# A change to a kernel

A Trainium2 kernel in raw Bass. Each change is traced through the code before it is run; then its result is given, and at the end why.

## The inputs

From the reference program:

~~~python
kernel_name = 'mk_gps_d2_gnn_r8_18c931'
~~~

The reference program's inputs, by name, type and shape:

~~~text
x: float32 [6250, 256]
src: int32 [100000]
dst: int32 [100000]
edge_weight: float32 [100000]
L0_gnn_W_l: float32 [256, 256]
L0_gnn_b_l: float32 [256]
L0_gnn_W_r: float32 [256, 256]
L0_gnn_b_r: float32 [256]
L0_gnn_att: float32 [8, 32]
L0_gnn_bias: float32 [256]
L0_mix_Wq: float32 [256, 256]
L0_mix_bq: float32 [256]
L0_mix_Wk: float32 [256, 256]
L0_mix_bk: float32 [256]
L0_mix_Wv: float32 [256, 256]
L0_mix_bv: float32 [256]
L0_mix_Wfc: float32 [256, 256]
L0_mix_bfc: float32 [256]
L0_ffn_Wg: float32 [256, 8]
L0_ffn_bg: float32 [8]
L0_ffn_W1: float32 [8, 256, 512]
L0_ffn_b1: float32 [8, 512]
L0_ffn_W2: float32 [8, 512, 256]
L0_ffn_b2: float32 [8, 256]
L1_gnn_W1: float32 [256, 64]
L1_gnn_b1: float32 [64]
L1_gnn_W2: float32 [64, 256]
L1_gnn_b2: float32 [256]
L1_mix_w_qkv: float32 [256, 768]
L1_mix_b_qkv: float32 [768]
L1_mix_kln_g: float32 [32]
L1_mix_kln_b: float32 [32]
L1_mix_vln_g: float32 [32]
L1_mix_vln_b: float32 [32]
L1_mix_w1: float32 [256, 256]
L1_mix_b1: float32 [256]
L1_mix_w2: float32 [256, 256]
L1_mix_b2: float32 [256]
L1_ffn_gate_w: float32 [256, 8]
L1_ffn_gate_b: float32 [8]
L1_ffn_w1: float32 [8, 256, 1024]
L1_ffn_b1: float32 [8, 1024]
L1_ffn_w2: float32 [8, 1024, 256]
L1_ffn_b2: float32 [8, 256]
~~~

## The kernel

This version passes the check below. Parts that the changes do not touch are left out, as marked.

~~~python
from contextlib import ExitStack
import numpy as np
import concourse.bass as bass
from concourse import mybir
ALU = mybir.AluOpType
ACT = mybir.ActivationFunctionType
AX = mybir.AxisListType
F32 = mybir.dt.float32
BF16 = mybir.dt.bfloat16
I32 = mybir.dt.int32
U32 = mybir.dt.uint32
P = 128
N = 6250
D = 256
E = 100000
H = 8
HC = D // H
KC = D // P
# ... lines 19 to 21 left out
NT = (E + P - 1) // P
EP = NT * P
GS = 8
NG = (NT + NB - 1 + GS - 1) // GS
NG += NG % 2
NS = NG * GS
# ... lines 28 to 32 left out
LW = D + H
AW = D + H + 2
CH = P // H
CS = NS // CH
CL = CS * P
MASKED = -1.0e30
EPS = 1e-5
SLOPE = 0.2
# ... lines 41 to 56 left out
    def did(self, ins):
        ins.then_inc(self.sem, 1)
        self.n += 1
# ... lines 60 to 68 left out
def pipeline(eng, count, unroll, *stages):
    stages = [(stage + (count,))[0:3] for stage in stages]
    most = max(lag for lag, _, _ in stages)
    def emit(k):
        for lag, work, n in stages:
            if 0 <= k - lag < n:
                work(k - lag, (k - lag) % unroll, (k - lag) // unroll)
    first = -(-most // unroll) + 1
    last = min(n for _, _, n in stages) // unroll
    if last - first < 2:
        first = last = 0
    for k in range(first * unroll):
        emit(k)
    if last > first:
        with eng.Fori(first, last) as i:
            for j in range(unroll):
                for lag, work, _ in stages:
                    work(i * unroll + (j - lag), (j - lag) % unroll, i + (j - lag) // unroll)
    for k in range(last * unroll, count + most):
        emit(k)
def at_least(k, n):
    return not isinstance(k, int) or k >= n
# ... lines 91 to 96 left out
def edge_steps(nc, m, a):
    with ExitStack() as ctx:
        def sb(name, shape, dt=F32):
            return ctx.enter_context(nc.sbuf_tensor("es_" + name, shape, dt))
        def ps(name):
            return ctx.enter_context(nc.psum_tensor("es_" + name, [P, 512], F32))
# ... lines 103 to 110 left out
        ones = sb("ones", [1, P])
# ... lines 112 to 145 left out
        with nc.Block() as block:
            @block.sync
            def _(sp):
# ... lines 149 to 152 left out
                sp.dma_start(m.src_p[0:E].rearrange("(a n) -> a n", a=16), a["src"].rearrange("(a n) -> a n", a=16)).then_inc(copied, 16)
# ... lines 154 to 172 left out
                sp.dma_start(m.btab, m.btab_d[0:NS].rearrange("(a n) -> a n", a=1)).then_inc(stored, 16)
                sp.dma_start(m.stab, m.stab_d[0:NS].rearrange("(a n) -> a n", a=1)).then_inc(stored, 16)
# ... lines 175 to 193 left out
            def _(pool):
                nc.gpsimd.memset(m.ident[:, :], 0.0).then_inc(identset, 1)
# ... lines 196 to 340 left out
def project_nodes(nc, m, a):
    with ExitStack() as ctx:
        def sb(name, shape, dt=F32):
            return ctx.enter_context(nc.sbuf_tensor("pn_" + name, shape, dt))
# ... lines 345 to 353 left out
        attc = sb("attc", [P, KC])
        attm = sb("attm", [P, KC, H])
        attl = sb("attl", [P, KC, H])
# ... lines 357 to 361 left out
        names = ("weights masked attset folded foldedback var std "
                 "xn_ready xn_free xt_made xt_ready xt_bank xt_used xtst0 xtst1 xl_made xr_made xl_back xr_back "
                 "xlst0 xlst1 gram_made onesset chain consts").split()
        s = {n: m.sem("pn_" + n) for n in names}
        xt_stored, xl_stored = [s["xtst0"], s["xtst1"]], [s["xlst0"], s["xlst1"]]
        with nc.Block() as block:
            @block.sync
            def _(sp):
# ... lines 370 to 372 left out
                for out, w in ((bl[:, 0:D], "L0_gnn_b_l"), (br[:, 0:D], "L0_gnn_b_r")):
                    sp.dma_start(out, a[w].partition_broadcast(P)).then_inc(s["weights"], 16)
                for out, w in ((bcol[:, 0, :], "L0_gnn_b_l"), (bcol[:, 1, :], "L0_gnn_b_r")):
                    sp.dma_start(out, a[w].rearrange("(c p) -> p c", p=P), allow_slow_non_contiguous=True).then_inc(s["weights"], 16)
                sp.dma_start(attc[:, :], a["L0_gnn_att"].rearrange("h c -> (h c)").rearrange("(c p) -> p c", p=P), allow_slow_non_contiguous=True).then_inc(s["weights"], 16)
# ... lines 378 to 390 left out
            def _(pool):
                nc.gpsimd.memset(attm[:, :, :], 1.0).then_inc(s["masked"], 1)
                pool.wait_ge(s["masked"], 1)
                nc.gpsimd.affine_select(out=attm[:, :, :], in_=attm[:, :, :], compare_op=ALU.is_ge, fill=0.0, base=0,
                                        pattern=[[P, KC], [-HC, H]], channel_multiplier=1).then_inc(s["masked"], 1)
                pool.wait_ge(s["masked"], 2)
                nc.gpsimd.affine_select(out=attm[:, :, :], in_=attm[:, :, :], compare_op=ALU.is_ge, fill=0.0, base=HC - 1,
                                        pattern=[[-P, KC], [HC, H]], channel_multiplier=-1).then_inc(s["masked"], 1)
            @block.vector
            def _(dve):
                c = Chain(dve, s["chain"])
# ... lines 402 to 410 stand in the diff
                                                      ALU.mult, ALU.add))
                c.sync()
                nc.vector.memset(m.ones[:, :], 1.0).then_inc(s["attset"], 1)
                dve.wait_ge(s["folded"], 1)
                for w, (wt, bt) in enumerate(((wl, bl), (wr, br))):
                    for q in range(KC):
                        c.did(nc.vector.tensor_copy(wt[:, q, D:LW], bank[w][:, H * q:H * q + H]))
                    c.did(nc.vector.tensor_copy(bt[:, D:LW], bank[w][:, H * KC:H * KC + H]))
                c.sync()
# ... lines 420 to 429 left out
                def evacuate(k, u, r):
# ... lines 431 to 433 left out
                    nc.vector.tensor_tensor(xls[:, u, :], xl_ps[u][:, 0:LW], bl[:, :], ALU.add).then_inc(s["xl_back"], 1)
                    dve.wait_ge(s["xr_made"], k + 1)
                    nc.vector.tensor_tensor(xr[:, bass.ds(k, 1), :].rearrange("p a d -> p (a d)"), xr_ps[u][:, 0:LW], br[:, :],
# ... lines 437 to 443 left out
            def _(act):
                finish_stats(None, act, 1, nc, m, st, None, s["var"], s["std"])
                def evacuate(k, u, r):
# ... lines 447 to 450 left out
                    nc.scalar.copy(xt[:, u, :], xt_ps[u][:, 0:D]).then_inc(s["xt_ready"], 1)
                pipeline(act, NB, 2, (0, evacuate))
            @block.tensor
            def _(pe):
                pe.wait_ge(s["attset"], 1)
                for w, wt in enumerate((wlt, wrt)):
                    for q in range(KC):
                        for h in range(KC):
                            nc.tensor.matmul(bank[w][:, H * q:H * q + H], wt[:, h, q * P:(q + 1) * P], attl[:, h, :],
                                             start=(h == 0), stop=(h == KC - 1))
                    for h in range(KC):
                        last = nc.tensor.matmul(bank[w][:, H * KC:H * KC + H], bwide[:, w, h, :], attl[:, h, :],
# ... lines 463 to 465 left out
                def turn(k, u, r):
                    pe.wait_ge(s["xn_ready"], k + 1)
                    if at_least(k, 2):
                        pe.wait_ge(s["xt_ready"], k - 1)
                    for q in range(KC):
                        last = nc.tensor.transpose(xt_ps[u][:, q * P:(q + 1) * P], xn[:, u, q * P:(q + 1) * P], m.ident[:, :])
                    last.then_inc(s["xt_made"], 1)
                def project(k, u, r):
                    pe.wait_ge(s["xt_ready"], k + 1)
                    for out, w, made, back in ((xl_ps[u], wl, "xl_made", "xl_back"), (xr_ps[u], wr, "xr_made", "xr_back")):
                        if at_least(k, 2):
                            pe.wait_ge(s[back], k - 1)
                        for q in range(KC):
                            last = nc.tensor.matmul(out[:, 0:LW], xt[:, u, q * P:(q + 1) * P], w[:, q, :],
# ... lines 480 to 486 left out
                                                start=first, stop=final)
                    last.then_inc(s["gram_made"], 1)
                pe.wait_ge(s["onesset"], 1)
                pipeline(pe, NB, 2, (0, turn), (0, gram), (1, project))
def score_edges(nc, m, a):
    with ExitStack() as ctx:
        def sb(name, shape, dt=F32):
            return ctx.enter_context(nc.sbuf_tensor("se_" + name, shape, dt))
        def ps(name, shape, dt=F32):
# ... lines 496 to 532 stand in the diff
                for c in range(CH):
                    sp.dma_start(key[c * H:(c + 1) * H, :], kd[c].partition_broadcast(H)).then_inc(s["keys"], 16)
                def store(h, u, r):
                    sp.wait_ge(landed[u], 16 * HS * (r + 1))
                    sp.dma_start(m.xj_d[bass.ds(h, 1)].rearrange("a p n -> (a p) n"),
                                 half_of(u).rearrange("p k d -> p (k d)")).then_inc(stored[u], 16)
                pipeline(sp, 2 * NG, 4, (0, store))
                sp.wait_ge(s["keys"], 16 * CH)
                for u in range(4):
# ... lines 542 to 557 stand in the diff
                        dve.wait_ge(landed[v // 2], 16 * HS * (r + 1))
                    if v % GP == 0:
# ... lines 560 to 581 stand in the diff
                    u, g, half = v // GP, 2 * r + v // GP, (v % GP) // 2
# ... lines 583 to 595 stand in the diff
                    if v % 2:
# ... lines 597 to 606 stand in the diff
                    g = 2 * r + v // GP
                    pe.wait_ge(s["oht_ready"], 2 * g + (v % GP) // 2 + 1)
                    if at_least(q, 2):
                        pe.wait_ge(s["z_ready"], q - 1)
                    blocks = blocks_of(nc, m, mybir.EngineType.PE, q * 2, 2)
                    for i in range(2):
# ... lines 613 to 640 stand in the diff
            return ctx.enter_context(nc.sbuf_tensor("ne_" + name, shape, dt))
        small, lnw, empty = sb("small", [P, NS]), sb("lnw", [P, NS]), sb("empty", [P, NS])
        cols = sb("cols", [P, 4])
        cki, carry = sb("cki", [P, 1]), sb("carry", [P, 2])
        rows = sb("rows", [1, 6, P])
        bank = [ctx.enter_context(nc.psum_tensor(f"ne_bank{i}", [P, 512], F32)) for i in range(4)]
        s = {n: m.sem("ne_" + n) for n in "w ln logw turned back cols rowps rows colps exps exped unturned done chain".split()}
        key, run = m.big1[:, 0:CL], m.big1[:, CL:2 * CL + 1]
        al, top = m.big0[:, 0:CL], m.big0[:, CL:2 * CL]
        exv = m.ex[:, :].rearrange("p (c j h) -> p c j h", c=CH, h=H)
        NQ4 = CS // 4
        assert CS % 4 == 0
        with nc.Block() as block:
            @block.vector
            def _(dve):
                c = Chain(dve, s["chain"])
                V = nc.vector
                w = m.w[:, 0:NS]
# ... lines 659 to 667 left out
                c.did(V.memset(run[:, CL:CL + 1], 0.0))
                c.did(V.tensor_tensor(run[:, 1:CL], key[:, 1:CL], key[:, 0:CL - 1], ALU.is_equal))
                c.sync()
                c.did(V.tensor_scalar(run[:, 1:CL], run[:, 1:CL], -1.0, -MASKED, ALU.add, ALU.mult))
# ... lines 672 to 676 left out
                V.tensor_tensor(top.rearrange("p (j c h) -> p c j h", c=CH, h=H), exv,
                                lnw[:, :].rearrange("p (c j) -> p c j", c=CH).unsqueeze(3).to_broadcast([P, CH, CS, H]),
# ... lines 679 to 694 left out
                for turn, (out, forward) in enumerate(((top, True), (key, False))):
                    scan(out, forward, MASKED)
                    V.tensor_copy(cols[:, 0:1], out[:, CL - 1:CL] if forward else out[:, 0:1]).then_inc(s["cols"], 1)
                    dve.wait_ge(s["rowps"], turn + 1)
# ... lines 699 to 721 left out
                    dve.wait_ge(s["colps"], turn + 1)
# ... lines 723 to 741 left out
            def _(pe):
# ... lines 743 to 749 left out
                for turn in range(2):
                    pe.wait_ge(s["cols"], turn + 1)
# ... lines 752 to 754 left out
                    pe.wait_ge(s["rows"], turn + 1)
                    nc.tensor.matmul(bank[1][:, 0:1], rows[:, 2, :], m.ones[0:1, 0:1], start=True, stop=True).then_inc(s["colps"], 1)
                for q in range(NQ4):
                    if q >= 4:
                        pe.wait_ge(s["done"], q - 3)
                    pe.wait_ge(s["exped"], min(4, (512 * (q + 1) * 4 - 1) // CL + 1))
# ... lines 761 to 764 left out
def aggregate_edges(nc, m, a):
    with ExitStack() as ctx:
        def sb(name, shape, dt=F32):
            return ctx.enter_context(nc.sbuf_tensor("ae_" + name, shape, dt))
        v = sb("v", [P, 4, GS, AW])
        oh = sb("oh", [P, 2, GS, P])
# ... lines 771 to 774 left out
        s = {n: m.sem("ae_" + n) for n in "in0 in1 in2 in3 oh_apart oh_ready low_ready high_ready ex_ready summed added zeroed".split()}
        landed = [s[f"in{u}"] for u in range(4)]
        LOW = 1
# ... lines 778 to 783 left out
        with nc.Block() as block:
            @block.sync
            def _(sp):
                sp.wait_ge(s["zeroed"], 1)
                def load(g, w, r):
                    if at_least(g, 4):
                        sp.wait_ge(s["summed"], GS * (g - 3))
                    for i in range(2):
                        sp.dma_start(v[:, w, i * GS // 2:(i + 1) * GS // 2, 0:LW],
                                     m.xj_d[bass.ds(2 * g + i, 1)].rearrange("a p (k d) -> (a p) k d", d=LW)).then_inc(landed[w], 16)
                pipeline(sp, NG, U, (0, load))
            @block.scalar
            def _(act):
                def weights(g, w, r):
                    act.wait_ge(landed[w], 32 * (r + 1))
                    nc.scalar.copy(v[:, w, :, D:LW], exps(g, 0, GS)).then_inc(s["ex_ready"], 1)
                def one_hot(g, w, r):
                    if at_least(g, 2):
                        act.wait_ge(s["summed"], GS * (g - 1))
                    for k in range(GS):
                        nc.scalar.activation(oh[:, w % 2, k, :], m.iota[:, :], ACT.Abs, bias=m.dl[:, bass.ds(g * GS + k, 1)],
                                             scale=-1.0).then_inc(s["oh_apart"], 1)
                    act.wait_ge(s["oh_apart"], GS * (g + 1))
                    nc.scalar.activation(oh[:, w % 2, :, :], oh[:, w % 2, :, :], ACT.Relu, bias=m.ones[:, 0:1], scale=-1.0)\
                        .then_inc(s["oh_ready"], 1)
                pipeline(act, NG, U, (0, one_hot), (0, weights))
            @block.gpsimd
            def _(pool):
                def scale_high(g, w, r):
                    pool.wait_ge(landed[w], 32 * (r + 1))
                    x, ex = scaled(w, g, LOW, GS)
                    nc.gpsimd.tensor_tensor(x, x, ex, ALU.mult).then_inc(s["high_ready"], 1)
                pipeline(pool, NG, U, (0, scale_high))
            @block.vector
            def _(dve):
                V = nc.vector
                V.memset(v[:, :, :, LW:AW], 1.0).then_inc(s["zeroed"], 1)
                def prepare(g, w, r):
                    dve.wait_ge(landed[w], 32 * (r + 1))
                    x, ex = scaled(w, g, 0, LOW)
                    V.tensor_tensor(x, x, ex, ALU.mult).then_inc(s["low_ready"], 1)
# ... lines 825 to 838 left out
                dve.wait_ge(s["added"], NS)
                V.tensor_tensor(acc[:, :, :], acc[:, :, :], acc1[:, :, :], ALU.add)
            @block.tensor
            def _(pe):
                def total(g, w, r):
                    pe.wait_ge(s["oh_ready"], g + 1)
                    pe.wait_ge(s["ex_ready"], g + 1)
                    pe.wait_ge(s["low_ready"], g + 1)
                    for k in range(GS):
                        if k == LOW:
                            pe.wait_ge(s["high_ready"], g + 1)
                        if at_least(g, 1):
                            pe.wait_ge(s["added"], GS * (g - 1) + k + 1)
                        nc.tensor.matmul(bank[k][:, 0:AW], oh[:, w % 2, k, :], v[:, w, k, :], start=True, stop=True)\
                            .then_inc(s["summed"], 1)
# ... lines 854 to 866 left out
def load_expert_weights0(act, m, a, loaded):
# ... lines 868 to 873 left out
    act.dma_start(m.b1_0.rearrange("p e f -> p (e f)"), a["L0_ffn_b1"].rearrange("e f -> (e f)").partition_broadcast(P)).then_inc(loaded, 16)
# ... lines 875 to 877 left out
def finish_attention(nc, m, a):
    with ExitStack() as ctx:
        def sb(name, shape, dt=F32):
            return ctx.enter_context(nc.sbuf_tensor("fa_" + name, shape, dt))
# ... lines 882 to 886 left out
        bias, bfc = sb("bias", [P, D]), sb("bfc", [P, D])
# ... lines 888 to 896 left out
        with nc.Block() as block:
            @block.sync
            def _(sp):
# ... lines 900 to 904 left out
                sp.dma_start(bias[:, :], a["L0_gnn_bias"].partition_broadcast(P)).then_inc(s["weights"], 16)
                sp.dma_start(bfc[:, :], a["L0_mix_bfc"].partition_broadcast(P)).then_inc(s["weights"], 16)
# ... lines 907 to 917 left out
            def _(pool):
# ... lines 919 to 928 left out
                def add_bias(k, u, r):
# ... lines 930 to 932 left out
                    nc.gpsimd.tensor_tensor(xb[:, u % 2, :], xs[:, u, :], bias[:, :], ALU.add).then_inc(s["xb_ready"], 1)
                pipeline(pool, NB, 4, (0, add_bias))
            @block.vector
            def _(dve):
                c = Chain(dve, s["chain"])
                V = nc.vector
                V.tensor_scalar(m.tmp0[:, :], m.acc[:, :, LW], 1.0, None, ALU.add).then_inc(s["sqrt_in"], 1)
# ... lines 940 to 970 left out
                V.tensor_tensor(bias[:, :], bias[:, :], bank[4][:, 0:D], ALU.add).then_inc(s["m0_back"], 1)
# ... lines 972 to 1050 left out
def route(nc, m, a, layer):
    with ExitStack() as ctx:
        def sb(name, shape, dt=F32):
            return ctx.enter_context(nc.sbuf_tensor(f"r{layer}_" + name, shape, dt))
# ... lines 1055 to 1077 left out
        with nc.Block() as block:
            @block.sync
            def _(sp):
                w, b = (("L0_ffn_Wg", "L0_ffn_bg"), ("L1_ffn_gate_w", "L1_ffn_gate_b"))[layer]
                sp.dma_start(wg[:, :, :], a[w].rearrange("(c p) n -> p c n", p=P)).then_inc(s["weights"], 16)
                sp.dma_start(bg[:, :], a[b].partition_broadcast(P)).then_inc(s["weights"], 16)
# ... lines 1084 to 1090 left out
            def _(pool):
# ... lines 1092 to 1106 left out
                def dispatch(g, u, r):
                    if at_least(g, 2):
                        pool.wait_ge(sent[u], 16 * 7 * pairs * r)
                    for e in range(pairs):
                        nc.gpsimd.tensor_copy(didx[:, u, e, :], m.slots[:, e, bass.ds(g * 7, 7)]).then_inc(s["indexed"], 1)
                    pool.wait_ge(s["d_ready"], 7 * g + 7)
                    pool.sem_inc(s["issued"], 1)
                    if layer == 1:
                        pool.wait_ge(s["r_ready"], 7 * g + 7)
                        pool.sem_inc(s["issued"], 1)
                        pool.wait_ge(s["t_ready"], 2 * (g + 1))
                        pool.sem_inc(s["issued"], 1)
                    pool.wait_ge(s["indexed"], pairs * (g + 1))
                    pool.sem_inc(s["issued"], 1)
# ... lines 1121 to 1238 left out
            def _(act):
# ... lines 1240 to 1246 left out
                def evacuate(k, u, r):
# ... lines 1248 to 1250 left out
                    nc.scalar.copy(xt[:, u, :], bank[u][:, 0:D]).then_inc(s["xt_ready"], 1)
# ... lines 1252 to 1262 left out
            def _(pe):
                def turn(k, u, r):
                    pe.wait_ge(s["xn_ready"], k + 1)
                    if at_least(k, 4):
                        pe.wait_ge(s["xt_ready"], k - 3)
                    for q in range(KC):
                        last = nc.tensor.transpose(bank[u][:, q * P:(q + 1) * P], xn[:, u, q * P:(q + 1) * P], m.ident[:, :])
                    last.then_inc(s["xt_made"], 1)
# ... lines 1271 to 1285 left out
def experts0(nc, m, a):
    with ExitStack() as ctx:
        def sb(name, shape, dt=F32):
            return ctx.enter_context(nc.sbuf_tensor("e0_" + name, shape, dt))
# ... lines 1290 to 1300 left out
        with nc.Block() as block:
# ... lines 1302 to 1363 left out
            def _(pe):
                def turn(j, u, r):
                    pe.wait_ge(x_in[u], 16 * (r + 1))
                    if at_least(j, 2):
                        pe.wait_ge(s["xt_ready"], j - 1)
                    for c in range(KC):
                        last = nc.tensor.transpose(xt_ps[u][:, c * P:(c + 1) * P], xs[:, u, c * P:(c + 1) * P], m.ident[:, :])
                    last.then_inc(s["xt_made"], 1)
# ... lines 1372 to 1403 left out
def combine_and_project(nc, m, a):
    with ExitStack() as ctx:
        def sb(name, shape, dt=F32):
            return ctx.enter_context(nc.sbuf_tensor("cp_" + name, shape, dt))
        G = 7
        NGR = NB // G
        idx = sb("idx", [P, 2, 2, G], U32)
# ... lines 1411 to 1419 left out
        with nc.Block() as block:
            @block.gpsimd
            def _(pool):
                def gather(g, u, r):
                    if at_least(g, 2):
                        pool.wait_ge(y_in[u], 16 * G * 2 * r)
                        pool.wait_ge(s["used"], g - 1)
                    for e in range(2):
                        nc.gpsimd.tensor_copy(idx[:, u, e, :], m.back[:, e, bass.ds(g * G, G)]).then_inc(s["indexed"], 1)
                    pool.wait_ge(s["indexed"], 2 * (g + 1))
                    pool.sem_inc(s["issued"], 1)
                    for i in range(G):
                        for e in range(2):
                            nc.gpsimd.indirect_dma_start(y[:, u, e, i, :], None, m.y0_d,
                                                         bass.IndirectOffsetOnAxis(ap=idx[:, u, e, i:i + 1], axis=0))\
                                .then_inc(y_in[u], 16)
# ... lines 1436 to 1449 left out
            def _(dve):
# ... lines 1451 to 1486 left out
                def scale(g, u, r):
# ... lines 1488 to 1494 left out
            def _(act):
                def finish(g, u, r):
                    act.wait_ge(s["var"], g + 1)
                    nc.scalar.activation(group(m.tmp1, g), group(m.tmp0, g), ACT.Sqrt).then_inc(s["std"], 1)
                    for i in range(G):
# ... lines 1500 to 1505 left out
                        nc.scalar.copy(xt[:, i, :], bank[i % 4][:, 0:D]).then_inc(s["xt_ready"], 1)
                pipeline(act, NGR, 2, (0, finish))
            @block.tensor
            def _(pe):
                def turn(g, i):
                    k = g * G + i
                    pe.wait_ge(s["xn_ready"], k + 1)
                    if at_least(g, 1) or i >= 3:
                        pe.wait_ge(s["xt_ready"], k - 2)
                    for q in range(KC):
                        last = nc.tensor.transpose(bank[i % 4][:, q * P:(q + 1) * P], xn[:, i, q * P:(q + 1) * P], m.ident[:, :])
                    last.then_inc(s["xt_made"], 1)
# ... lines 1518 to 1536 left out
def convolve(nc, m, a, which):
    with ExitStack() as ctx:
        def sb(name, shape, dt=F32):
            return ctx.enter_context(nc.sbuf_tensor(f"v{which}_" + name, shape, dt))
        NR = NG // 2
        rows = m.big0[:, 2 * NB * MH:2 * NB * MH + RING * MH].rearrange("p (r n) -> p r n", n=MH)
        oh = sb("oh", [P, 2, GS, P])
        xt = sb("xt", [P, D])
        bank = [ctx.enter_context(nc.psum_tensor(f"v{which}_bank{i}", [P, 512], F32)) for i in range(8)]
        s = {n: m.sem(f"v{which}_" + n) for n in "in0 in1 tiles_in oh_ready summed added started xt_in weights".split()}
        landed = [s["in0"], s["in1"]]
        iota = bank[3 + which][:, 0:P]
# ... lines 1549 to 1571 left out
        with nc.Block() as block:
            @block.gpsimd
            def _(pool):
                for g in range(TG):
                    if g >= 2:
                        pool.wait_ge(landed[g % 2], 16 * GS * (g // 2))
                        pool.sem_inc(s["tiles_in"], 1)
                    if g + NB // GS + 2 > RING // GS:
                        pool.wait_ge(s["summed"], g + NB // GS + 2 - RING // GS)
                    for t in range(g * GS, min((g + 1) * GS, NT)):
                        nc.gpsimd.indirect_dma_start(rows[:, t % RING, :], None, table,
                                                     bass.IndirectOffsetOnAxis(ap=m.srct[:, t:t + 1], axis=0)).then_inc(landed[g % 2], 16)
                for g in (TG - 2, TG - 1):
                    pool.wait_ge(landed[g % 2], 16 * (GS * (g // 2) + min(GS, NT - g * GS)))
                    pool.sem_inc(s["tiles_in"], 1)
            @block.sync
            def _(sp):
                if which == 0:
                    w = a["L1_mix_w_qkv"].rearrange("(c p) (h t d) -> c t p h d", p=P, h=H, t=3)
                    b = a["L1_mix_b_qkv"].rearrange("(h t d) -> t h d", h=H, t=3)
                    for t in range(2):
                        for c in range(KC):
                            sp.dma_start(wkv[:, c, t, :, :], w[c, 1 + t]).then_inc(s["weights"], 16)
                        sp.dma_start(bkv[:, t, :, :], b[1 + t].partition_broadcast(P)).then_inc(s["weights"], 16)
                    sp.dma_start(b1row[:, :], a["L1_gnn_b1"].partition_broadcast(P)).then_inc(s["weights"], 16)
                else:
# ... lines 1598 to 1612 left out
                    sp.dma_start(b2[:, :], a["L1_mix_b2"].partition_broadcast(P)).then_inc(s["weights"], 16)
# ... lines 1614 to 1624 left out
            def _(dve):
                V = nc.vector
                V.tensor_copy(iota, m.iota[:, :]).then_inc(s["started"], 1)
# ... lines 1628 to 1640 left out
                def one_hot(g, u):
                    if at_least(g, 2):
                        dve.wait_ge(s["summed"], g - 1)
                    V.tensor_tensor(oh[:, u, :, :], iota.unsqueeze(1).to_broadcast([P, GS, P]),
                                    m.dl[:, bass.ds(g * GS, GS)].unsqueeze(2).to_broadcast([P, GS, P]),
                                    ALU.is_equal).then_inc(s["oh_ready"], 1)
# ... lines 1647 to 1655 left out
                def variance(k, u, r):
                    dve.wait_ge(s["squared"], k + 1)
                    V.tensor_reduce(var[:, :, :], sq[:, :, :, :], AX.X, ALU.add).then_inc(s["summed16"], 1)
# ... lines 1659 to 1662 left out
                def scale(k, u, r):
# ... lines 1664 to 1669 left out
                    wide = rstd[:, :, :].unsqueeze(3).to_broadcast([P, 2, H, HC])
# ... lines 1671 to 1696 left out
                def refresh():
                    dve.wait_ge(s["added"], NS)
# ... lines 1699 to 1712 left out
                def fold():
                    c = Chain(dve, s["chain"])
                    wide = lambda row: row[:, :].unsqueeze(1).to_broadcast([P, P // HC, HC])
# ... lines 1716 to 1745 left out
            def _(act):
# ... lines 1747 to 1763 left out
                if which == 0:
                    pipeline(act, NB, 1, (1, root), (0, square))
                    act.wait_ge(s["kv_used"], NB)
                    for q in range(KC):
                        nc.scalar.copy(m.gram[:, q, 0:P + 1], bank[4 + q][:, 0:P + 1]).then_inc(s["sums_out"], 1)
                        nc.scalar.copy(m.gram[:, q, P + 1:2 * P + 1], bank[6 + q][:, 0:P]).then_inc(s["sums_out"], 1)
# ... lines 1770 to 1774 left out
            def _(pe):
                def total(g, u):
                    pe.wait_ge(s["oh_ready"], g + 1)
                    if at_least(g, 2):
                        pe.wait_ge(s["added"], GS * (g - 1))
                    tiles = tiles_needed(nc, m, mybir.EngineType.PE, g)
                    at = slots_of(nc, m, mybir.EngineType.PE, g * GS, GS)
                    pe.wait_ge(s["tiles_in"], tiles)
                    for k in range(GS):
                        last = nc.tensor.matmul(bank[u][:, k * MH:(k + 1) * MH], oh[:, u, k, :], of_block(rows, at[k]),
                                                start=True, stop=True)
                    last.then_inc(s["summed"], 1)
# ... lines 1787 to 1842 left out
def finish_convolution(nc, m, a):
    with ExitStack() as ctx:
        def sb(name, shape, dt=F32):
            return ctx.enter_context(nc.sbuf_tensor("fc_" + name, shape, dt))
        w2, ut, us = sb("w2", [MH + 1, D]), sb("ut", [MH + 1, 4, P]), sb("us", [P, 4, MH])
        bank = [ctx.enter_context(nc.psum_tensor(f"fc_bank{i}", [P, 512], F32)) for i in range(6)]
        s = {n: m.sem("fc_" + n) for n in "weights ones u_ready ut_made ut_ready made res_ready stat".split()}
        with nc.Block() as block:
# ... lines 1851 to 1855 left out
            def _(dve):
                V = nc.vector
                V.memset(ut[MH:MH + 1, :, :], 1.0).then_inc(s["ones"], 1)
                def scale(k, u, r):
# ... lines 1860 to 1871 left out
            def _(act):
                def evacuate(k, u, r):
# ... lines 1874 to 1876 left out
                    nc.scalar.copy(ut[0:MH, u, :], bank[u][0:MH, 0:P]).then_inc(s["ut_ready"], 1)
                pipeline(act, NB, 4, (0, evacuate))
            @block.tensor
            def _(pe):
                def turn(k, u, r):
                    if at_least(k, 4):
                        pe.wait_ge(s["ut_ready"], k - 3)
                    pe.wait_ge(s["u_ready"], k + 1)
                    nc.tensor.matmul(bank[u][0:MH, 0:P], us[:, u, :], m.ident[:, :], start=True, stop=True).then_inc(s["ut_made"], 1)
# ... lines 1886 to 1891 left out
                pe.wait_ge(s["ones"], 1)
# ... lines 1893 to 1901 left out
def experts1(nc, m, a):
    with ExitStack() as ctx:
        def sb(name, shape, dt=F32):
            return ctx.enter_context(nc.sbuf_tensor("e1_" + name, shape, dt))
        FC, UT = F1 // P, CT // 2
# ... lines 1907 to 1915 left out
        idx = sb("idx", [P, 2, UT], U32)
# ... lines 1917 to 1923 left out
        with nc.Block() as block:
# ... lines 1925 to 1940 left out
            def _(pool):
                def scatter(j, v, r):
                    u = v % 2
                    pool.wait_ge(s["indexed"], j + 1)
                    pool.sem_inc(s["issued"], 1)
                    pool.wait_ge(s["finished"], j + 1)
                    pool.sem_inc(s["issued"], 1)
# ... lines 1948 to 1954 left out
            def _(dve):
# ... lines 1956 to 1966 left out
                def finish(j, v, r):
# ... lines 1968 to 1973 left out
                    V.tensor_copy(idx[:, u, :], xs[v][:, :, RW - 1]).then_inc(s["indexed"], 1)
# ... lines 1975 to 1982 left out
                    for i in range(3):
                        c.sync()
                        dve.sem_inc(s["issued"], 1)
# ... lines 1986 to 1996 left out
            def _(act):
                def relu(j, v, r):
# ... lines 1999 to 2001 left out
                    for f in range(FC):
                        act.wait_ge(s["h_made"], FC * j + f + 1)
                        nc.scalar.activation(ht[:, f, 0:used[v % 2]], h_ps[f % 2][:, 0:used[v % 2]], ACT.Relu,
                                             bias=b1e[:, v // 2, f:f + 1]).then_inc(s["h_ready"], 1)
                pipeline(act, NU, 4, (0, relu))
            @block.tensor
            def _(pe):
                def turn(j, v, r):
                    pe.wait_ge(x_in[v], 16 * (r + 1))
                    if at_least(j, 1):
                        pe.wait_ge(s["xt_ready"], KC * j)
                    for q in range(KC):
                        for t in range(UT):
                            last = nc.tensor.transpose(xt_ps[q][:, t * P:(t + 1) * P], xs[v][:, t, q * P:(q + 1) * P], m.ident[:, :])
                    last.then_inc(s["xt_made"], 1)
# ... lines 2017 to 2028 left out
                def down(j, v, r):
# ... lines 2030 to 2038 left out
                    nc.tensor.transpose(xt_ps[0][0:1, 0:P], m.ident[:, 0:1], m.ident[:, :]).then_inc(s["down"], 1)
                pipeline(pe, NU, 4, (1, up), (0, turn), (1, down))
def memory(nc, ctx):
    m = Chip()
    def sb(name, shape, dt=F32):
        return ctx.enter_context(nc.sbuf_tensor(name, shape, dt))
# ... lines 2045 to 2053 left out
    m.xnt_d, m.xl_d = dram("xnt_d", [NB, P, D]), dram("xl_d", [NB, P, LW])
    m.ident, m.iota, m.ones = sb("ident", [P, P]), sb("iota", [P, P]), sb("ones", [P, P])
    tabs = sb("tabs", [3, NS], I32)
    m.btab, m.stab, m.need = tabs[0:1, :], tabs[1:2, :], tabs[2:3, 0:NG]
    m.need_d = dram("need_d", [SPAD], I32)
    m.src, m.dl = sb("src_steps", [P, NS], U32), sb("dl_steps", [P, NS])
    m.w = sb("w_steps", [P, NS])
    m.srct = sb("src_tiles", [P, NT], U32)
    m.stab_d = dram("stab_d", [SPAD], I32)
    m.buf0_d, m.y0_d = dram("buf0_d", [T0 * P, D]), dram("y0_d", [T0 * P, D])
    m.buf1_d = dram("buf1_d", [NE * CT * P, RW])
    m.dinv, m.prob, m.st, m.e8 = sb("dinv", [P, NB]), sb("prob", [P, NB]), sb("st", [P, NB, 6]), sb("e8", [P, NE])
    m.slots, m.back, m.etab = sb("slots", [P, 2, NB], U32), sb("back", [P, 2, NB], U32), sb("etab", [1, T0], I32)
    m.xj_d = dram("xj_d", [2 * NG, P, GS // 2 * LW])
# ... lines 2068 to 2074 stand in the diff
    m.notfirst = gram[:, 0:NE * NB].rearrange("p (e b) -> p e b", e=NE)
    m.t_d = dram("t_d", [NB, P, MH])
    m.m2, m.c2 = sb("m2", [P, KC, D]), sb("c2", [P, KC])
    m.big0, m.big1 = sb("big0", [P, 2 * CL]), sb("big1", [P, 2 * CL + 8])
    m.table = m.big0[:, 0:NB * MH].rearrange("p (b n) -> p b n", n=MH)
    m.agg = m.big0[:, NB * MH:2 * NB * MH].rearrange("p (b n) -> p b n", n=MH)
    return m
def build(nc, a, out):
    with ExitStack() as ctx:
# ... lines 2084 to 2098 left out
        for which in range(2):
# ... lines 2100 to 2124 left out
~~~

## The check

Each version is built for the chip and then run in the instruction-level simulator with its race detector on. The run must end, and the outputs must be finite and agree with the reference within bounds. A version can fail by a data race, a semaphore race, a deadlock, NaN or inf, wrong values, a read of memory that it has not written, or a refusal by the build. The simulator fills memory that was never written with NaN and refuses most reads of bytes that still belong to an earlier tile.

## Change 1, to the kernel above

~~~diff
--- before.py
+++ after.py
@@ -402,9 +402,7 @@
                 dve.wait_ge(s["weights"], 16 * 9)
                 dve.wait_ge(s["masked"], 3)
                 for q in range(KC):
-                    c.did(nc.vector.tensor_scalar(m.atta[:, q, :], attm[:, q, :], attc[:, q:q + 1], (1 - SLOPE) / 2,
-                                                  ALU.mult, ALU.mult))
-                    c.did(nc.vector.tensor_scalar(attl[:, q, :], attm[:, q, :], attc[:, q:q + 1], (1 + SLOPE) / 2,
+                    c.did(nc.vector.tensor_scalar(attl[:, q, :], attm[:, q, :], attc[:, q:q + 1], SLOPE,
                                                   ALU.mult, ALU.mult))
                     for w in range(2):
                         c.did(nc.vector.tensor_scalar(bwide[:, w, q, :], m.iota[:, :], 0.0, bcol[:, w, q:q + 1],
@@ -496,37 +494,33 @@
             return ctx.enter_context(nc.psum_tensor("se_" + name, shape, dt))
         GP = GS // 2
         HS = GS // 2
-        idx = sb("idx", [P, 4, HS], U32)
-        xj = sb("xj", [P, 2, GS, LW])
+        xj = m.big1[:, CL:CL + 2 * GS * LW].rearrange("p (u k d) -> p u k d", u=2, k=GS)
         half_of = lambda u: xj[:, u // 2, (u % 2) * HS:(u % 2 + 1) * HS, :]
         oh, identb = sb("oh", [P, 2, GS, P], BF16), sb("identb", [P, P], BF16)
         oht = sb("oht", [P, 2, GS, P])
         z = sb("z", [P, 2, GS, LW])
-        zt = sb("zt", [P, 2, 512])
-        oht_ps = ps("oht_ps", [P, 4 * P], BF16)
+        w = sb("w", [P, 2, 2, D])
+        attb = sb("attb", [P, D])
+        oht_ps = [ps(f"oht_ps{i}", [P, 8 * P], BF16) for i in range(2)]
         z_ps = [ps(f"z_ps{i}", [P, 2, 512]) for i in range(2)]
-        zt_ps = [ps(f"zt_ps{i}", [P, 512]) for i in range(2)]
-        al_ps = ps("al_ps", [P, 512])
         s = {n: m.sem("se_" + n) for n in
-             "indexed issued xj0 xj1 xj2 xj3 st0 st1 st2 st3 oh_ready oht_made oht_ready z_made z_ready zt_made zt_ready att_made al_ready keys".split()}
+             "xj0 xj1 xj2 xj3 st0 st1 st2 st3 att_in att_scaled oh_apart oh_ready oht_made oht_ready z_made z_ready weighed totalled al_ready keys".split()}
         landed, stored = [s[f"xj{u}"] for u in range(4)], [s[f"st{u}"] for u in range(4)]
         key = m.big1[:, 0:CL]
         table = m.xl_d.rearrange("b p d -> (b p) d")
         with nc.Block() as block:
             @block.gpsimd
             def _(pool):
-                def gather(h, u, r):
-                    if at_least(h, 4):
+                for h in range(2 * NG):
+                    u, r = h % 4, h // 4
+                    if h >= 4:
                         pool.wait_ge(landed[u], 16 * HS * r)
                         pool.wait_ge(s["z_ready"], 2 * h - 6)
                         pool.wait_ge(stored[u], 16 * r)
-                    nc.gpsimd.tensor_copy(idx[:, u, :], m.src[:, bass.ds(h * HS, HS)]).then_inc(s["indexed"], 1)
-                    pool.wait_ge(s["indexed"], h + 1)
-                    pool.sem_inc(s["issued"], 1)
                     for k in range(HS):
+                        t = h * HS + k
                         nc.gpsimd.indirect_dma_start(half_of(u)[:, k, :], None, table,
-                                                     bass.IndirectOffsetOnAxis(ap=idx[:, u, k:k + 1], axis=0)).then_inc(landed[u], 16)
-                pipeline(pool, 2 * NG, 4, (0, gather))
+                                                     bass.IndirectOffsetOnAxis(ap=m.src[:, t:t + 1], axis=0)).then_inc(landed[u], 16)
             @block.sync
             def _(sp):
                 kd = m.key_d[0:NS, :].rearrange("(c j) e -> c (j e)", c=CH)
@@ -542,16 +536,11 @@
                     sp.wait_ge(stored[u], 16 * (2 * NG // 4))
             @block.vector
             def _(dve):
-                nc.vector.tensor_copy(identb[:, :], m.ident[:, :])
-                def one_hot(q, v, r):
-                    if v % GP:
-                        return
-                    u, g = v // GP, 2 * r + v // GP
-                    if at_least(q, 2 * GP):
-                        dve.wait_ge(s["oht_made"], 2 * (g - 1))
-                    nc.vector.tensor_tensor(oh[:, u, :, :], m.iota[:, :].unsqueeze(1).to_broadcast([P, GS, P]),
-                                            m.dl[:, bass.ds(g * GS, GS)].unsqueeze(2).to_broadcast([P, GS, P]),
-                                            ALU.is_equal).then_inc(s["oh_ready"], 1)
+                nc.vector.tensor_copy(identb[:, :], m.ident[:, :]).then_inc(s["att_scaled"], 1)
+                dve.wait_ge(s["att_in"], 16)
+                nc.vector.tensor_scalar(attb[:, :], attb[:, :], 1 - SLOPE, None, ALU.mult).then_inc(s["att_scaled"], 1)
+                dve.wait_ge(s["att_scaled"], 2)
+                wide = attb[:, :].unsqueeze(1).to_broadcast([P, 2, D])
                 def add(q, v, r):
                     u, k = v // GP, 2 * (v % GP)
                     if v % 2 == 0:
@@ -560,22 +549,43 @@
                         if at_least(q, 2 * GP):
                             dve.wait_ge(s["al_ready"], 2 * r + v // GP - 1)
                     dve.wait_ge(s["z_made"], q + 1)
-                    if at_least(q, 2 * GP):
-                        dve.wait_ge(s["zt_made"], q - (2 * GP - 1))
                     nc.vector.tensor_tensor(z[:, u, k:k + 2, :], z_ps[v % 2][:, :, 0:LW], xj[:, u, k:k + 2, :],
                                             ALU.add).then_inc(s["z_ready"], 1)
+                def weigh(q, v, r):
+                    u, k = v // GP, 2 * (v % GP)
+                    dve.wait_ge(s["z_ready"], q + 1)
+                    if at_least(q, 2):
+                        dve.wait_ge(s["totalled"], q - 1)
+                    nc.vector.scalar_tensor_tensor(w[:, v % 2, :, :], z[:, u, k:k + 2, 0:D], 0.0, wide,
+                                                   ALU.max, ALU.mult).then_inc(s["weighed"], 1)
+                def total(q, v, r):
+                    dve.wait_ge(s["weighed"], q + 1)
+                    nc.vector.tensor_reduce(m.ex[:, bass.ds(q * 2 * H, 2 * H)],
+                                            w[:, v % 2, :, :].rearrange("p k (h c) -> p (k h) c", h=H), AX.X, ALU.add)\
+                        .then_inc(s["totalled"], 1)
                 def scores(q, v, r):
                     if v % GP != GP - 1:
                         return
                     u, g = v // GP, 2 * r + v // GP
-                    dve.wait_ge(s["att_made"], q + 1)
-                    dve.wait_ge(s["z_ready"], q + 1)
-                    nc.vector.tensor_tensor(m.ex[:, bass.ds(g * GS * H, GS * H)].rearrange("p (k h) -> p k h", h=H),
-                                            al_ps[:, 0:GS * H].rearrange("p (k h) -> p k h", h=H), z[:, u, :, D:LW],
-                                            ALU.add).then_inc(s["al_ready"], 1)
-                pipeline(dve, NS // 2, 2 * GP, (7, scores), (0, one_hot), (3, add))
+                    dve.wait_ge(s["totalled"], q + 1)
+                    ex = m.ex[:, bass.ds(g * GS * H, GS * H)].rearrange("p (k h) -> p k h", h=H)
+                    nc.vector.tensor_tensor(ex, ex, z[:, u, :, D:LW], ALU.add).then_inc(s["al_ready"], 1)
+                pipeline(dve, NS // 2, 2 * GP, (0, add), (1, weigh), (2, total), (3, scores))
             @block.scalar
             def _(act):
+                act.dma_start(attb[:, :], a["L0_gnn_att"].rearrange("h c -> (h c)").partition_broadcast(P)).then_inc(s["att_in"], 16)
+                def one_hot(q, v, r):
+                    if v % GP:
+                        return
+                    u, g = v // GP, 2 * r + v // GP
+                    if at_least(q, 2 * GP):
+                        act.wait_ge(s["oht_made"], 2 * (g - 1))
+                    for k in range(GS):
+                        nc.scalar.activation(oh[:, u, k, :], m.iota[:, :], ACT.Abs, bias=m.dl[:, bass.ds(g * GS + k, 1)],
+                                             scale=-1.0).then_inc(s["oh_apart"], 1)
+                    act.wait_ge(s["oh_apart"], GS * (g + 1))
+                    nc.scalar.activation(oh[:, u, :, :], oh[:, u, :, :], ACT.Relu, bias=m.ones[:, 0:1], scale=-1.0)\
+                        .then_inc(s["oh_ready"], 1)
                 def one_hot_turned(q, v, r):
                     if v % 2:
                         return
@@ -583,13 +593,9 @@
                     act.wait_ge(s["oht_made"], 2 * g + half + 1)
                     if at_least(q, 2 * GP):
                         act.wait_ge(s["z_made"], GP * (g - 1))
-                    nc.scalar.copy(oht[:, u, 4 * half:4 * half + 4, :].rearrange("p k n -> p (k n)"), oht_ps[:, :]).then_inc(s["oht_ready"], 1)
-                def absolute(q, v, r):
-                    act.wait_ge(s["zt_made"], q + 1)
-                    if at_least(q, 2):
-                        act.wait_ge(s["att_made"], q - 1)
-                    nc.scalar.activation(zt[:, v % 2, :], zt_ps[v % 2][:, :], ACT.Abs).then_inc(s["zt_ready"], 1)
-                pipeline(act, NS // 2, 2 * GP, (0, one_hot_turned), (5, absolute))
+                    nc.scalar.copy(oht[:, u, 4 * half:4 * half + 4, :].rearrange("p k n -> p (k n)"), oht_ps[half][:, 0:4 * P])\
+                        .then_inc(s["oht_ready"], 1)
+                pipeline(act, NS // 2, 2 * GP, (0, one_hot), (4, one_hot_turned))
             @block.tensor
             def _(pe):
                 def turn_one_hot(q, v, r):
@@ -597,10 +603,10 @@
                         return
                     u, g, half = v // GP, 2 * r + v // GP, (v % GP) // 2
                     pe.wait_ge(s["oh_ready"], g + 1)
-                    if at_least(q, 2):
-                        pe.wait_ge(s["oht_ready"], 2 * g + half)
+                    if at_least(q, 2 + 2):
+                        pe.wait_ge(s["oht_ready"], 2 * g + half - 1)
                     for k in range(4):
-                        last = nc.tensor.transpose(oht_ps[:, k * P:(k + 1) * P], oh[:, u, 4 * half + k, :], identb[:, :])
+                        last = nc.tensor.transpose(oht_ps[half][:, k * P:(k + 1) * P], oh[:, u, 4 * half + k, :], identb[:, :])
                     last.then_inc(s["oht_made"], 1)
                 def expand(q, v, r):
                     u, k = v // GP, 2 * (v % GP)
@@ -613,28 +619,8 @@
                         last = nc.tensor.matmul(z_ps[v % 2][:, i, 0:LW], oht[:, u, k + i, :], of_block(m.xr, blocks[i]),
                                                 start=True, stop=True)
                     last.then_inc(s["z_made"], 1)
-                def turn(q, v, r):
-                    u, k = v // GP, 2 * (v % GP)
-                    pe.wait_ge(s["z_ready"], q + 1)
-                    if at_least(q, 2):
-                        pe.wait_ge(s["zt_ready"], q - 1)
-                    for i in range(2):
-                        for c in range(KC):
-                            last = nc.tensor.transpose(zt_ps[v % 2][:, i * D + c * P:i * D + (c + 1) * P],
-                                                       z[:, u, k + i, c * P:(c + 1) * P], m.ident[:, :])
-                    last.then_inc(s["zt_made"], 1)
-                def attend(q, v, r):
-                    k, g = 2 * (v % GP), 2 * r + v // GP
-                    pe.wait_ge(s["zt_ready"], q + 1)
-                    if v % GP == 0 and at_least(q, GP):
-                        pe.wait_ge(s["al_ready"], g)
-                    for i in range(2):
-                        for c in range(KC):
-                            last = nc.tensor.matmul(al_ps[:, (k + i) * H:(k + i + 1) * H],
-                                                    zt[:, v % 2, i * D + c * P:i * D + (c + 1) * P], m.atta[:, c, :],
-                                                    start=(c == 0), stop=(c == KC - 1))
-                    last.then_inc(s["att_made"], 1)
-                pipeline(pe, NS // 2, 2 * GP, (0, turn_one_hot), (2, expand), (4, turn), (6, attend))
+                pe.wait_ge(s["att_scaled"], 1)
+                pipeline(pe, NS // 2, 2 * GP, (0, turn_one_hot), (2, expand))
 def normalise_edges(nc, m, a):
     with ExitStack() as ctx:
         def sb(name, shape, dt=F32):
@@ -2068,7 +2054,6 @@
     m.ex = sb("ex", [P, NS * H])
     m.mean, m.rstd = sb("mean", [P, NB]), sb("rstd", [P, NB])
     m.tmp0, m.tmp1 = sb("tmp0", [P, NB]), sb("tmp1", [P, NB])
-    m.atta = sb("atta", [P, KC, H])
     m.kvt, m.bd = sb("kvt", [P, KC, P]), sb("bd", [P, KC, P])
     gram = sb("gram", [P, KC * (D + 1)])
     m.gram = gram[:, :].rearrange("p (c n) -> p c n", c=KC)
~~~

### Trace

1. Hunks in order.
 - `project_nodes`: `m.atta` is no longer written; `attl` is scaled by `SLOPE` instead of `(1 + SLOPE) / 2`.
 - `score_edges` allocations: `xj` becomes a view of `m.big1`. `idx`, `zt`, `zt_ps` and `al_ps` go; `w` and `attb` are new. `oht_ps` becomes two tiles.
 - Pool: the gather is a Python loop with static offsets into `m.src`.
 - DVE: `one_hot` leaves; `weigh` and `total` arrive; `scores` reads `m.ex` instead of `al_ps`.
 - ACT: gains the `attb` DMA and `one_hot`, and loses `absolute`.
 - PE: loses `turn` and `attend`, and gains a wait on `att_scaled`.
 - `memory`: `m.atta` goes.

2. Arithmetic. Leaky ReLU with slope s is s·z + (1−s)·max(z,0). The folded columns D:LW of `xl` and `xr` now carry s·att·z. `weigh` computes `max(z, 0.0)` times `wide`, and `wide` is `attb` times `1 - SLOPE`. `total` sums c within each head, and `scores` adds `z[:, u, :, D:LW]`. The identity holds. No printed line still uses `m.atta`; other uses could only stand in omitted lines.

3. Constants. NT = 782. G = 7 with NGR = NB // G fits NB = 49 (6250/128 rounded up). NG = 837 // 8 = 104, which is even. NS = 832, CS = 52, CL = 6656. `pipeline` runs 416 pair steps in trips of 8, so `last` = 52.

4. Space. `xj` covers columns 6656 to 6656 + 2·8·264 = 10880 of `big1`, whose width is 13320. `key` holds 0 to 6655, so the key DMAs and the gathers never share bytes. Could `m.xr` lie there? It needs 49·264 = 12936 columns, and `key` is already filled in this phase while `xr` is read, so 6664 columns could not hold it. `run` in `normalise_edges` overlaps `xj`, but that is a later block, and the sync engine's closing waits on `stored[u]` at 16·52 follow the last store. SBUF shrinks: `w` and `attb` add 5120 bytes per partition, while `xj` alone frees 16896.

5. PSUM. Two `oht_ps` tiles of 1024 bf16 take 2 KiB each, one bank apiece. Two `z_ps` tiles take two banks each. That makes six of eight.

6. Gather, `u, r = h % 4, h // 4`. At h=4: `landed[0]` ≥ 64, `z_ready` ≥ 2, `stored[0]` ≥ 16. Half 0 is read by adds q=0 and 1, and two increments cover them. At h=100: r=25, `z_ready` ≥ 194, and half 96 uses q=192 and 193, so the count is exact. At h=207: t ends at 831, the last column of `m.src`. Dropping `idx` removes the `indexed` and `issued` steps, and nothing else waits on them. `m.src` is not written in this block by any printed line. The add for q waits `landed[v // 2]` ≥ 64(r+1), and the next round cannot increment that semaphore before the store has completed.

7. Setup order. The identity copy used to be covered for PE by DVE's `oh_ready`, which now comes from ACT. Can PE read `identb` early? `pe.wait_ge(s["att_scaled"], 1)` stands before the pipeline. Two DVE instructions increment that semaphore, so can the second one meet the wait? The Trainium skill's PSUM page says the VectorE queue is strict FIFO, and the second op is also behind `dve.wait_ge(s["att_in"], 16)`. The copy's increment is the first. `attb` is then scaled in place, and the wait for 2 precedes every `weigh`.

8. ACT `one_hot`. `Abs` of dl − iota gives bf16 values that are zero only on a match for integer labels. `Relu` of 1 − x leaves 1 or 0. Eight increments per group match `GS * (g + 1)`. Reuse of `oh[u]` at g=2 waits `oht_made` ≥ 2, which is both halves of group 0. `m.ones` is set in `project_nodes`. Bias and dynamic column have the form that `aggregate_edges` uses. The bf16 output goes to SBUF, so PSUM's write-dtype rule does not apply.

9. `oht_ps` reuse. PE writes bank `half` for (g, half) after `oht_ready` ≥ 2g+half−1. At g=1, half=0 this is 1, which is the copy of (0,0). At g=1, half=1 it is 2, which is (0,1). For q=0 and q=2 the banks are fresh. ACT may read one half while PE writes the other, but these are separate banks.

10. Does moving `one_hot` to ACT's queue close a cycle?
 - ACT step 0 makes g0. Step 4 makes g1 with no `oht_made` wait, then copies (0,0).
 - PE step 0 turns (0,0). Step 2 turns (0,1) without an `oht_ready` wait, then expands q=0 on `oht_ready` ≥ 1. So `oht_made` is 2 before ACT step 8 needs it for g2.
 - In general ACT step 4g+8 needs PE step 4g+2. The expands before that need 2g copies, the last of them at ACT step 4g+2, which is earlier.
 - Copy (g,0), at ACT step 4g+4, waits `z_made` ≥ 4(g−1). That needs expands of group g−2, whose copies are long issued.
 The order is acyclic.

11. DVE. At trip k the order is add(k), weigh(k−1), total(k−2), scores(k−3).
 - `weigh` waits `z_ready` ≥ q+1. For `w[:, v % 2]` reuse it waits `totalled` ≥ q−1, and total(q−2) is issued one trip earlier.
 - `total` waits `weighed` ≥ q+1 and writes `m.ex` columns 16q to 16q+15. Scores for group g wait `totalled` ≥ 4g+4, then read 64g to 64g+63, the same four pairs.
 - Removing the `zt_made` wait from `add` raises a question over reuse of z: at q=8, `al_ready` ≥ 1. Scores of group 0 come after all four totals, hence all four weighs, so every reader of slot 0 is finished. At q=412, g=103 and `al_ready` ≥ 102 covers group 101.
 - Scores for q=3 is issued at trip 6, before trip 8, so this is no self-deadlock.

12. Operands. `scalar_tensor_tensor` has two SBUF tensors starting at partition 0, so the Trainium skill's VectorE hazard for different quadrants does not arise. Its shape is [P,2,256] throughout. The `(k h) c` view merges since 8·32 = 256. `tensor_reduce` in fp32 gives [P,16]. The bf16 PSUM read by ACT's copy is allowed.

13. Dynamic trips. DVE has `most` 3 and starts at trip 2, so q ≥ 13. ACT starts at q ≥ 12. `at_least` taken as true is correct there, since all thresholds are at most 8.

14. Weighing. No ordering, capacity or arithmetic fault remains in the printed lines. The riskiest new access is PE's read of `identb` now that the one-hot comes from ACT, closed by `pe.wait_ge(s["att_scaled"], 1)`; next is the reuse of z, closed by the `al_ready` wait. The forecast is a pass, with residual doubt over omitted lines that might use `m.atta` or the tail of `big1`.

Verdict before the run: it passes the check (chance of passing: 90 in 100).

### Result

The version passed the check. It also gave the right result on a Trainium2 chip.

## Why change 1 passed

A near version failed with a data race:

~~~text
RaceCondition: Single-core race (core 0)
READ(se_identb) without proper synchronization with prior op WRITE(se_identb) which is DVE instruction #304, but this READ is only synchronized with DVE instructions through #303.
Prior Instruction I-4021 : DVE TensorCopy out=[dt.bfloat16@se_identb_set:[[128, 128], [1, 128]]] in=[dt.float32@ident_set:[[128, 128], [1, 128]]]  update:S[se_att_scaled]++1
[cut]
~~~

From that version to this one:

~~~diff
--- before.py
+++ after.py
@@ -620,4 +620,5 @@
                                                 start=True, stop=True)
                     last.then_inc(s["z_made"], 1)
+                pe.wait_ge(s["att_scaled"], 1)
                 pipeline(pe, NS // 2, 2 * GP, (0, turn_one_hot), (2, expand))
 def normalise_edges(nc, m, a):
~~~

The easiest place to break was the bf16 identity. DVE writes `identb` with `nc.vector.tensor_copy(identb[:, :], m.ident[:, :])`, and PE reads it in every `nc.tensor.transpose(oht_ps[half]...)`. Before the change the one-hots also came from DVE, after that copy, so PE's wait on `oh_ready` covered it. Now ACT raises `oh_ready`, and the first `one_hot` trips in ACT wait on nothing from DVE. That wait therefore no longer orders the copy before the read.

The near version's message names the pair: a READ of `se_identb` against DVE #304, with synchronization only through #303. Instruction I-4021, the TensorCopy, already carries `update:S[se_att_scaled]++1`; nobody on PE waited for it. The single added line is `pe.wait_ge(s["att_scaled"], 1)`, ahead of PE's pipeline.

The threshold 1 is enough because the copy is the first incrementer. The scaling of `attb` also increments the semaphore, but it follows on the VectorE queue, which the PSUM page calls strict FIFO.

The deciding rule comes from the code and the message: a read on another engine than its writer's, with no barrier between them, needs a wait that covers the completion of its writer, and `oh_ready` stopped being such a wait when its producer moved. This version passed in the simulator and on a Trainium2 chip; the near version on a chip is not run.

The trace in hindsight. The forecast was right. Step 7 decided it: it noted that `oh_ready` "now comes from ACT", asked whether PE could read `identb` early, and closed the question with `pe.wait_ge(s["att_scaled"], 1)`, the very line that the near version lacks. Recounted: 416 pair steps, `last` = 52, `xj` ending at column 10880 of 13320, and the `oht_ready` thresholds 1 and 2 at g=1.

Steps 2 and 4 leaned on left-out lines, for other uses of `m.atta` and for the home of `m.xr`. The pass settles that neither one breaks this check.

To carry over. When work moves from one engine to another, list every buffer that the old engine's semaphore also covered, constants written once at the start included, and find for each reader the wait that now covers its writer.
